# A change to a kernel

A Trainium2 kernel in raw Bass. Each change is traced through the code before it is run; then its result is given, and at the end why.

## The inputs

The reference program's inputs, by name, type and shape:

~~~text
x: float32 [4, 512, 128]
ctx_1024: float32 [4, 77, 128]
L0_ffn_gate_w: float32 [128, 8]
L0_ffn_bias: float32 [8]
L0_ffn_up_w: float32 [8, 128, 512]
L0_ffn_up_b: float32 [8, 512]
L0_ffn_down_w: float32 [8, 512, 128]
L0_ffn_down_b: float32 [8, 128]
L0_ffn_sw_up: float32 [128, 512]
L0_ffn_sb_up: float32 [512]
L0_ffn_sw_down: float32 [512, 128]
L0_ffn_sb_down: float32 [128]
~~~

## The kernel

This version passes the check below. Parts that the changes do not touch are left out, as marked.

~~~python
from contextlib import ExitStack
import concourse.bass as bass
from concourse import mybir
F32 = mybir.dt.float32
F16 = mybir.dt.float16
U32 = mybir.dt.uint32
ALU = mybir.AluOpType
ACT = mybir.ActivationFunctionType
AX_X = mybir.AxisListType.X
P = 128
B, S, H = 4, 512, 128
SMALL = 77
TILES = B * S // P
TPB = S // P
BLOCKS = 16
W = S // BLOCKS
STEPS = SMALL + BLOCKS - 1
LANES = B * BLOCKS
CHUNKS = 4
CHUNK = STEPS // CHUNKS
PAD = BLOCKS - 1
ROWS = SMALL + 2 * PAD
BIG = 1e30
EPS = 1e-5
E, TOP = 8, 2
I = 4 * H
NCH = I // P
SLOTS = 3
EXPERT_TILES = -(-((TOP * B * S + E * (P - 1)) // P) // SLOTS) * SLOTS
ROUNDS = EXPERT_TILES // SLOTS
WSCALE = 256.0
OUT_SCALE = 0.1
def build(nc, x, ctx_in, gate_w, gate_b, up_w, up_b, down_w, down_b, sw_up, sb_up, sw_down, sb_down, out):
    with ExitStack() as stack:
        def sb(name, shape, dt=F32):
            return stack.enter_context(nc.sbuf_tensor(name, shape, dt))
        def sem(name):
            return stack.enter_context(nc.semaphore(name))
        banks = [stack.enter_context(nc.psum_tensor(f"bank{i}", [P, 512], F32)) for i in range(8)]
        arena_a = sb("arena_a", [P, STEPS * (W + 1)])
        arena_b = sb("arena_b", [P, (STEPS + 1) * (W + 1)])
        arena_c = sb("arena_c", [P, STEPS * (W + 1)])
        arena_d = sb("arena_d", [P, STEPS * (W + 2)])
# ... lines 44 to 47 left out
        arena_e = sb("arena_e", [P, STEPS * W])
        arena_f = sb("arena_f", [P, STEPS * (W + 1)])
        arena_g = sb("arena_g", [P, (STEPS + 1) * (W + 1)])
        up = arena_e[0:LANES, :].rearrange("l (s w) -> l s w", w=W)
# ... lines 52 to 61 left out
        ident = sb("ident", [P, P])
# ... lines 63 to 78 left out
        up_hi = sb("up_hi", [P, (E + 1) * I], F16)
        up_lo = sb("up_lo", [P, (E + 1) * I], F16)
        down_hi = sb("down_hi", [P, (E + 1) * I], F16)
        down_lo = sb("down_lo", [P, (E + 1) * I], F16)
# ... lines 83 to 86 left out
        bias_ld = sb("bias_ld", [64, I])
        bias_hi = sb("bias_hi", [64, I], F16)
        bias_rows = sb("bias_rows", [P, I], F16)
        expert_sel = sb("expert_sel", [P, E * P], F16)
        sb_upT = sb("sb_upT", [P, NCH])
        down_b_all = sb("down_b_all", [E + 1, H])
        rank_key = sb("rank_key", [P, E])
# ... lines 94 to 106 left out
        before = sb("before", [P, P], F16)
        ones16 = sb("ones16", [P, P], F16)
        carry_on = sb("carry_on", [P, E, TILES])
        thresholds = sb("thresholds", [P, TILES])
        tile_no = sb("tile_no", [1, EXPERT_TILES])
        in_tile = sb("in_tile", [P, E, TILES])
        running = sb("running", [P, E, TILES])
        offset = sb("offset", [P, E, TILES])
        exceeds = sb("exceeds", [P, E, TILES])
        tiles_of = sb("tiles_of", [P, E])
        tiles_upto = sb("tiles_upto", [P, E])
        tiles_before = sb("tiles_before", [P, E])
# ... lines 119 to 123 left out
        tile_expert = sb("tile_expert", [1, EXPERT_TILES], U32)
        yT_hi = arena_a[:, 0:TILES * P // 2].bitcast(F16)
        yT_lo = arena_a[:, TILES * P // 2:TILES * P].bitcast(F16)
# ... lines 127 to 129 left out
        def within(arena, start, shape, dt=F32):
            n = 1
            for m in shape:
                n *= m
            n = n // 2 if dt == F16 else n
            view = arena[:, start:start + n]
            view = view.bitcast(F16) if dt == F16 else view
            names = " ".join("abc"[:len(shape)])
            sizes = dict(zip("abc", shape))
            return view.rearrange(f"p ({names}) -> p {names}", **sizes), start + n
        x_flat = x_sb[:].rearrange("p n d -> p (n d)")
        yT_flat = yT[:].rearrange("p b s -> p (b s)")
        total, at = within(x_flat, 0, (2, TPB, H))
        result, at = within(x_flat, at, (2, TPB, H))
        hid, at = within(yT_flat, 0, (SLOTS, I))
        x_row, at = within(yT_flat, at, (SLOTS, H))
        shared_hi, at = within(arena_e, 0, (2, NCH, S), F16)
        y_row, at = within(arena_e, at, (SLOTS, H))
        xT_hi, at = within(arena_e, at, (SLOTS, P), F16)
        xT_lo, at = within(arena_e, at, (SLOTS, P), F16)
        shared_lo, at = within(arena_f, 0, (2, NCH, S), F16)
        hid_hi, at = within(arena_f, at, (SLOTS, I), F16)
        hid_lo, at = within(arena_g, 0, (SLOTS, I), F16)
        shared_g, at = within(arena_g, at, (2, S))
        zeros = sb("zeros", [P, H])
        peak = sb("peak", [P, B, TPB])
        peak_eps = sb("peak_eps", [P, B, TPB])
        inv_peak = sb("inv_peak", [P, B, TPB])
        dist_dram = nc.dram_tensor("dist_dram", (B, ROWS, S), F32, kind="Internal")
        path_dram = nc.dram_tensor("path_dram", (B, ROWS, S), F32, kind="Internal")
        sorted_dram = nc.dram_tensor("sorted_dram", (EXPERT_TILES * P, H), F32, kind="Internal")
        expert_dram = nc.dram_tensor("expert_dram", (EXPERT_TILES * P, H), F32, kind="Internal")
        x_in = [sem(f"x_in{b}") for b in range(B)]
        ctx_ld = sem("ctx_ld")
        small_ld = sem("small_ld")
# ... lines 165 to 168 left out
        ffn_const_ready = sem("ffn_const_ready")
        pool_step = sem("pool_step")
# ... lines 171 to 219 left out
        gatesT_ready = sem("gatesT_ready")
        slots_ready = sem("slots_ready")
        table_ready = sem("table_ready")
        zeroed = sem("zeroed")
        scattered = sem("scattered")
        x_row_in = [sem(f"x_row_in{k}") for k in range(SLOTS)]
        xT_in_psum = sem("xT_in_psum")
        xT_hi_ready = sem("xT_hi_ready")
        xT_ready = sem("xT_ready")
        up_done = sem("up_done")
        gelu_done = sem("gelu_done")
        hid_hi_ready = sem("hid_hi_ready")
        hid_ready = sem("hid_ready")
        y_done = sem("y_done")
        y_row_ready = sem("y_row_ready")
        y_row_out = [sem(f"y_row_out{k}") for k in range(SLOTS)]
        s_up_done = sem("s_up_done")
# ... lines 237 to 245 left out
        out_done = [sem(f"out_done{i}") for i in range(2)]
        x_tiles = x.rearrange("b (n p) d -> b p n d", p=P)
        out_tiles = out.rearrange("b (n p) d -> b p n d", p=P)
        UP_BANK, XT_BANK, Y_BANK, S_UP_BANK, S_DOWN_BANK = 0, 3, 4, 5, 7
        def batch_tiles(b):
            return slice(b * TPB, (b + 1) * TPB)
        def skewed(dram, b, s0, s1):
            last = BLOCKS - 1
            return bass.AP(tensor=dram, offset=(b * ROWS + PAD + s0 - last) * S + last * W,
                           ap=[[S - W, BLOCKS], [S, s1 - s0], [1, W]])
        block = stack.enter_context(nc.Block())
        @block.sync
        def _(sp):
# ... lines 259 to 280 left out
            with nc.allow_non_contiguous_dma(reason="512 numbers, once"):
                sp.dma_start(sb_upT[:], sb_up.rearrange("(c p) -> p c", p=P)).then_inc(small_ld, 16)
            sp.wait_ge(ffn_const_ready, 1)
            sp.dma_start(sorted_dram.ap().rearrange("(j p) d -> p j d", p=P),
                         zeros[:].unsqueeze(1).to_broadcast([P, EXPERT_TILES, H])).then_inc(zeroed, 16)
            for e in range(E + 1):
                for m in range(2):
                    n = 2 * e + m
                    if n >= 2:
                        sp.wait_ge(halves_lo, n - 1)
                    if m == 0:
                        sp.dma_start(stage[:, 0, :], up_w[e] if e < E else sw_up).then_inc(stage_ld[0], 16)
                    else:
                        src = down_w[e] if e < E else sw_down
# ... lines 295 to 302 left out
            sp.wait_ge(path_out, 16 * B * CHUNKS)
            for b in range(B):
                sp.dma_start(path_rows[:, b, :], path_dram.ap()[b, PAD:PAD + SMALL, :]).then_inc(rows_in[b], 16)
            def load(j, k):
                sp.dma_start(x_row[:, k, :], sorted_dram.ap()[bass.ds(j * P, P), :]).then_inc(x_row_in[k], 16)
            def store(j, k):
                sp.wait_ge(y_row_ready, j + 1)
                sp.dma_start(expert_dram.ap()[bass.ds(j * P, P), :], y_row[:, k, :]).then_inc(y_row_out[k], 16)
            sp.wait_ge(scattered, 16 * TOP * TILES)
            for k in range(SLOTS):
                load(k, k)
            for k in range(SLOTS):
                sp.wait_ge(xT_in_psum, k + 1)
                load(SLOTS + k, k)
                if k == 2:
                    store(0, 0)
            with sp.Fori(1, ROUNDS - 1) as i:
                for k in range(SLOTS):
                    sp.wait_ge(xT_in_psum, i * SLOTS + (k + 1))
                    load(i * SLOTS + (k + SLOTS), k)
                    store(i * SLOTS + (k - 2), (k - 2) % SLOTS)
            for j in range(EXPERT_TILES - SLOTS - 2, EXPERT_TILES):
                store(j, j % SLOTS)
            for b in range(B):
                sp.wait_ge(result_ready, b + 1)
# ... lines 328 to 331 left out
        def _(pool):
            pool.memset(ident[:], 0.0).then_inc(pool_step, 1)
            pool.memset(ones[:], 1.0)
            pool.memset(eps[:], EPS)
# ... lines 336 to 353 left out
            pool.memset(before[:], 1.0)
            pool.memset(ones16[:], 1.0)
            pool.memset(carry_on[:], 1.0)
            pool.iota(thresholds[:], pattern=[[P, TILES]], base=0, channel_multiplier=0,
                      allow_small_or_imprecise_dtypes=True)
            pool.iota(tile_no[:], pattern=[[1, EXPERT_TILES]], base=0, channel_multiplier=0,
                      allow_small_or_imprecise_dtypes=True).then_inc(pool_step, 1)
            pool.wait_ge(pool_step, 3)
            pool.memset(carry_on[:, :, 0], 0.0)
            pool.affine_select(out=before[:], in_=before[:], compare_op=ALU.is_ge, fill=0.0, base=-1,
                               pattern=[[1, P]], channel_multiplier=-1)
            sel = expert_sel[:].rearrange("p (e t) -> p e t", e=E)
            pool.affine_select(out=sel, in_=sel, compare_op=ALU.not_equal, fill=1.0, base=0,
                               pattern=[[-1, E], [0, P]], channel_multiplier=1).then_inc(pool_step, 1)
            pool.wait_ge(pool_step, 4)
            pool.affine_select(out=sel, in_=sel, compare_op=ALU.not_equal, fill=1.0, base=-32,
                               pattern=[[-1, E], [0, P]], channel_multiplier=1).then_inc(ffn_const_ready, 1)
            pool.wait_ge(small_hi, 1)
            pool.tensor_tensor(bias_rows[32:32 + E, :], bias_ld[32:32 + E, :], bias_hi[32:32 + E, :], ALU.subtract
                               ).then_inc(pool_step, 1)
            pool.wait_ge(pool_step, 5)
            pool.tensor_tensor(gate_lo[:], gate_ld[:], gate_hi[:], ALU.subtract).then_inc(weights_ready, 1)
            for e in range(E + 1):
                cols = slice(e * I, (e + 1) * I)
                for m, (hi, lo) in enumerate(((up_hi, up_lo), (down_hi, down_lo))):
                    pool.wait_ge(halves_hi, 2 * e + m + 1)
                    pool.tensor_tensor(lo[:, cols], stage[:, m, :], hi[:, cols], ALU.subtract).then_inc(halves_lo, 1)
            pool.wait_ge(zeroed, 16)
            pool.wait_ge(slots_ready, 1)
            for t in range(TILES):
# ... lines 384 to 397 left out
        def _(act):
# ... lines 399 to 444 left out
            for b in range(B):
                act.activation(gatesT[:, b * S:(b + 1) * S], banks[b][0:E + 1, :], ACT.Copy).then_inc(gatesT_ready, 1)
            def shared_pair(q):
                for n in range(2 * q * NCH, (2 * q + 2) * NCH):
                    act.wait_ge(s_up_done, n + 1)
                    if n >= 2:
                        act.wait_ge(s_hid_ready, n - 1)
                    act.activation(shared_g[:, n % 2, :], banks[S_UP_BANK + n % 2][:], ACT.Gelu,
                                   bias=sb_upT[:, n % NCH:n % NCH + 1], scale=1.0 / WSCALE).then_inc(s_gelu_done, 1)
            def x_high(j, k):
                act.wait_ge(xT_in_psum, j + 1)
                act.activation(xT_hi[:, k, :], banks[XT_BANK][:, 0:P], ACT.Copy).then_inc(xT_hi_ready, 1)
            def gelu(j, k, first=False):
                act.wait_ge(up_done, j + 1)
                if not first:
                    act.wait_ge(hid_ready, j - 2)
                act.activation(hid[:, k, :], banks[UP_BANK + k][:], ACT.Gelu, scale=1.0 / WSCALE
                               ).then_inc(gelu_done, 1)
            def y_copy(j, k, i, first=False):
                act.wait_ge(y_done, j + 1)
                if not first:
                    act.wait_ge(y_row_out[k], i * 16)
                act.activation(y_row[:, k, :], banks[Y_BANK][:, 0:H], ACT.Copy).then_inc(y_row_ready, 1)
            shared_pair(0)
            x_high(0, 0)
            x_high(1, 1)
            for k in range(SLOTS):
                gelu(k, k, first=True)
                x_high(k + 2, (k + 2) % SLOTS)
                if k == 2:
                    y_copy(0, 0, 0, first=True)
            for j in range(SLOTS, 2 * SLOTS):
                gelu(j, j % SLOTS)
                x_high(j + 2, (j + 2) % SLOTS)
                y_copy(j - 2, (j - 2) % SLOTS, 1, first=(j - 2 < SLOTS))
            with act.Fori(2, ROUNDS - 1) as i:
                for k in range(SLOTS):
                    j = i * SLOTS + k
                    gelu(j, k)
                    x_high(j + 2, (k + 2) % SLOTS)
                    y_copy(j - 2, (k - 2) % SLOTS, i - 1 if k < 2 else i)
            for j in range(EXPERT_TILES - SLOTS, EXPERT_TILES + 2):
                if j < EXPERT_TILES:
                    gelu(j, j % SLOTS)
                if j + 2 < EXPERT_TILES:
                    x_high(j + 2, (j + 2) % SLOTS)
                y_copy(j - 2, (j - 2) % SLOTS, (j - 2) // SLOTS)
            shared_pair(1)
        @block.tensor
        def _(pe):
            pe.wait_ge(const_ready, 1)
            pe.wait_ge(ctx_ld, 16)
            for b in range(B):
                mm = pe.transpose(banks[7][:, b * SMALL:(b + 1) * SMALL], ctx_sb[:, b, :], ident[0:SMALL, 0:SMALL])
            mm.then_inc(ctxT_in_psum, 1)
            for b in range(B):
                for n in range(TPB):
# ... lines 502 to 537 left out
            for t in range(TILES):
                mm = pe.transpose(banks[t // TPB][0:E + 1, t % TPB * P:(t % TPB + 1) * P], gates[:, t, :], ident[:])
            mm.then_inc(gatesT_in_psum, 1)
            pe.wait_ge(halves_lo, 2 * (E + 1))
            pe.wait_ge(slots_ready, 1)
            def three_passes(o, a_hi, a_lo, b_hi, b_lo, start, stop):
                pe.matmul(o, a_hi, b_hi, start=start, stop=False)
                pe.matmul(o, a_hi, b_lo, start=False, stop=False)
                return pe.matmul(o, a_lo, b_hi, start=False, stop=stop)
            def shared_up(b):
                for c in range(NCH):
                    n = b * NCH + c
                    if n >= 2:
                        pe.wait_ge(s_gelu_done, n - 1)
                    w = slice(E * I + c * P, E * I + (c + 1) * P)
                    t = slice(b * S, (b + 1) * S)
                    three_passes(banks[S_UP_BANK + n % 2][:], up_hi[:, w], up_lo[:, w], yT_hi[:, t], yT_lo[:, t],
                                 True, True).then_inc(s_up_done, 1)
            def shared_down(b):
                pe.wait_ge(s_hid_ready, (b + 1) * NCH)
                pe.wait_ge(gatesT_ready, B)
                if b:
                    pe.wait_ge(acc_ready, b)
                for n in range(TPB):
                    o = banks[S_DOWN_BANK][:, n * H:(n + 1) * H]
                    t = b * TPB + n
                    pe.matmul(o, gatesT[:, t * P:(t + 1) * P], down_b_all[:], start=True, stop=False)
                    for c in range(NCH):
                        w = slice(E * I + c * P, E * I + (c + 1) * P)
                        h = slice(n * P, (n + 1) * P)
                        mm = three_passes(o, shared_hi[:, b % 2, c, h], shared_lo[:, b % 2, c, h],
                                          down_hi[:, w], down_lo[:, w], False, c == NCH - 1)
                mm.then_inc(s_down_done, 1)
            def shared_pair(q):
                for b in (2 * q, 2 * q + 1):
                    shared_up(b)
                for b in (2 * q, 2 * q + 1):
                    shared_down(b)
            def turn(j, k, r):
                pe.wait_ge(x_row_in[k], (r + 1) * 16)
                pe.transpose(banks[XT_BANK][:, 0:P], x_row[:, k, :], ident[:]).then_inc(xT_in_psum, 1)
            def expert(j):
                return pe.value_load(tile_expert[0:1, bass.ds(j, 1)], min_val=0, max_val=E - 1)
            def up(j, k, first=False):
                e = expert(j)
                pe.wait_ge(xT_ready, j + 1)
                if not first:
                    pe.wait_ge(gelu_done, j - 2)
                for c in range(NCH):
                    o = banks[UP_BANK + k][:, c * P:(c + 1) * P]
                    pe.matmul(o, bias_rows[:, c * P:(c + 1) * P], expert_sel[:, bass.ts(e, P)], start=True, stop=False)
                    w = bass.ds(e * I + c * P, P)
                    mm = three_passes(o, up_hi[:, w], up_lo[:, w], xT_hi[:, k, :], xT_lo[:, k, :], False, True)
                mm.then_inc(up_done, 1)
            def down(j, k, first=False):
                e = expert(j)
                pe.wait_ge(hid_ready, j + 1)
                if not first:
                    pe.wait_ge(y_row_ready, j)
                for c in range(NCH):
                    w = bass.ds(e * I + c * P, P)
                    h = slice(c * P, (c + 1) * P)
                    mm = three_passes(banks[Y_BANK][:, 0:H], hid_hi[:, k, h], hid_lo[:, k, h], down_hi[:, w],
                                      down_lo[:, w], c == 0, c == NCH - 1)
                mm.then_inc(y_done, 1)
            def later_turn(j, k, r):
                pe.wait_ge(xT_ready, j)
                turn(j, k, r)
            shared_pair(0)
            pe.wait_ge(table_ready, 1)
            turn(0, 0, 0)
            later_turn(1, 1, 0)
            for j in range(SLOTS):
                up(j, j, first=True)
                later_turn(j + 2, (j + 2) % SLOTS, (j + 2) // SLOTS)
                if j == 2:
                    down(0, 0, first=True)
            with pe.Fori(1, ROUNDS - 1) as i:
                for k in range(SLOTS):
                    j = i * SLOTS + k
                    up(j, k)
                    later_turn(j + 2, (k + 2) % SLOTS, i if k == 0 else i + 1)
                    down(j - 2, (k - 2) % SLOTS)
            for j in range(EXPERT_TILES - SLOTS, EXPERT_TILES + 2):
                if j < EXPERT_TILES:
                    up(j, j % SLOTS)
                if j + 2 < EXPERT_TILES:
                    later_turn(j + 2, (j + 2) % SLOTS, (j + 2) // SLOTS)
                down(j - 2, (j - 2) % SLOTS)
            shared_pair(1)
        @block.vector
        def _(dve):
            def norm_stats(src, b, stats_sem, var_sem):
                for n in range(b * TPB, (b + 1) * TPB):
                    ins = dve.bn_stats(stats[:, n, :], src[:, n, :])
                ins.then_inc(stats_sem, 1)
                dve.wait_ge(stats_sem, b + 1)
                for n in range(b * TPB, (b + 1) * TPB):
                    ins = dve.bn_aggr(mv[:, n, :], stats[:, n, :])
                ins.then_inc(var_sem, 1)
            def norm_apply(src, b, sd_sem, rstd_sem, y_sem):
                t = batch_tiles(b)
                dve.wait_ge(sd_sem, b + 1)
                dve.reciprocal(rstd[:, t], sd[:, t]).then_inc(rstd_sem, 1)
                dve.wait_ge(rstd_sem, b + 1)
                for n in range(b * TPB, (b + 1) * TPB):
                    ins = dve.tensor_scalar(y[:, n, :], src[:, n, :], mv[:, n, 0:1], rstd[:, n:n + 1],
                                            ALU.subtract, ALU.mult)
                    if y_sem is y_ready:
                        ins.then_inc(y_sem, 1)
                if y_sem is not y_ready:
                    ins.then_inc(y_sem, 1)
# ... lines 650 to 722 left out
            for b in range(B):
                dve.wait_ge(y2T_hi_ready, b + 1)
                dve.tensor_tensor(yT_lo[:, b * S:(b + 1) * S], banks[4 + b][:], yT_hi[:, b * S:(b + 1) * S],
                                  ALU.subtract).then_inc(y2T_lo_ready, 1)
            def per_tile(v):
                return v.unsqueeze(2).to_broadcast([P, TILES, E])
            def per_expert(v):
                return v.unsqueeze(1).to_broadcast([P, TILES, E])
            def each_tile(v):
                return v.unsqueeze(2).to_broadcast([P, E, TILES])
            steps = [0]
            def routed(ins):
                steps[0] += 1
                ins.then_inc(route, 1)
                dve.wait_ge(route, steps[0])
            dve.wait_ge(logits_in_psum, 1)
            dve.scalar_tensor_tensor(logits[:], banks[0][:, 0:TILES * E].rearrange("p (n e) -> p n e", e=E),
                                     1.0 / WSCALE, per_expert(gate_b_sb[:]), ALU.mult, ALU.add).then_inc(logits_ready, 1)
            dve.wait_ge(score_ready, 1)
            for k, sc in enumerate((score, score2)):
# ... lines 743 to 747 left out
                if k == 0:
                    routed(dve.scalar_tensor_tensor(score2[:], pick[:, 0], -4.0, score[:], ALU.mult, ALU.add))
            dve.tensor_tensor(picked[:], pick[:, 0], pick[:, 1], ALU.add).then_inc(picked_ready, 1)
            routed(dve.scalar_tensor_tensor(denom[:], top[:, 0, :], 1e-6, top[:, 1, :], ALU.add, ALU.add))
            routed(dve.reciprocal(denom[:], denom[:]))
# ... lines 753 to 756 left out
            routed(dve.tensor_tensor_scan(running[:].rearrange("p e n -> p (e n)"),
                                          carry_on[:].rearrange("p e n -> p (e n)"),
                                          in_tile[:].rearrange("p e n -> p (e n)"), 0.0, ALU.mult, ALU.add))
            routed(dve.tensor_tensor(exceeds[:], each_tile(running[:, :, TILES - 1]),
                                     thresholds[:].unsqueeze(1).to_broadcast([P, E, TILES]), ALU.is_gt))
            routed(dve.tensor_tensor(offset[:], running[:], in_tile[:], ALU.subtract))
            routed(dve.tensor_reduce(tiles_of[:], exceeds[:], AX_X, ALU.add))
            routed(dve.tensor_tensor_scan(tiles_upto[:], ones[:, 0:E], tiles_of[:], 0.0, ALU.mult, ALU.add))
            routed(dve.tensor_tensor(tiles_before[:], tiles_upto[:], tiles_of[:], ALU.subtract))
            routed(dve.scalar_tensor_tensor(offset[:], each_tile(tiles_before[:]), float(P), offset[:], ALU.mult, ALU.add))
            routed(dve.tensor_tensor(place[:], banks[4][:, 0:P].rearrange("p (n e) -> p n e", e=E),
                                     offset[:].rearrange("p e n -> p n e"), ALU.add))
            for k in range(TOP):
# ... lines 770 to 772 left out
            for k in range(TOP):
                routed(dve.scalar_tensor_tensor(part[:, k], pick[:, k], WSCALE, per_tile(weight[:, k, :]),
                                                ALU.mult, ALU.mult))
            dve.tensor_tensor(gates[:, :, 0:E], part[:, 0], part[:, 1], ALU.add).then_inc(gates_ready, 1)
            routed(dve.tensor_tensor(past[:], tiles_upto[0:1, :].unsqueeze(1).to_broadcast([1, EXPERT_TILES, E]),
                                     tile_no[:].unsqueeze(2).to_broadcast([1, EXPERT_TILES, E]), ALU.is_le))
            routed(dve.tensor_reduce(tile_expert_f[:], past[:], AX_X, ALU.add))
            dve.tensor_scalar(tile_expert[:], tile_expert_f[:], float(E - 1), None, ALU.min).then_inc(table_ready, 1)
            def shared_pair(q):
                for b in (2 * q, 2 * q + 1):
                    for c in range(NCH):
                        n = b * NCH + c
                        dve.wait_ge(s_gelu_done, n + 1)
                        if b >= 2:
                            dve.wait_ge(s_down_done, b - 1)
                        dve.tensor_copy(shared_hi[:, b % 2, c, :], shared_g[:, n % 2, :]).then_inc(s_hi_ready, 1)
                        dve.wait_ge(s_hi_ready, n + 1)
                        dve.tensor_tensor(shared_lo[:, b % 2, c, :], shared_g[:, n % 2, :], shared_hi[:, b % 2, c, :],
                                          ALU.subtract).then_inc(s_hid_ready, 1)
                for b in (2 * q, 2 * q + 1):
                    dve.wait_ge(s_down_done, b + 1)
                    dve.tensor_copy(acc[:, b * TPB * H:(b + 1) * TPB * H], banks[S_DOWN_BANK][:]).then_inc(acc_ready, 1)
            def x_low(j, k):
                dve.wait_ge(xT_hi_ready, j + 1)
                dve.tensor_tensor(xT_lo[:, k, :], banks[XT_BANK][:, 0:P], xT_hi[:, k, :], ALU.subtract
                                  ).then_inc(xT_ready, 1)
            def hidden_halves(j, k, first=False):
                dve.wait_ge(gelu_done, j + 1)
                if not first:
                    dve.wait_ge(y_done, j - 2)
                dve.tensor_copy(hid_hi[:, k, :], hid[:, k, :]).then_inc(hid_hi_ready, 1)
                dve.wait_ge(hid_hi_ready, j + 1)
                dve.tensor_tensor(hid_lo[:, k, :], hid[:, k, :], hid_hi[:, k, :], ALU.subtract).then_inc(hid_ready, 1)
            shared_pair(0)
            x_low(0, 0)
            x_low(1, 1)
            for j in range(SLOTS):
                hidden_halves(j, j, first=True)
                x_low(j + 2, (j + 2) % SLOTS)
            with dve.Fori(1, ROUNDS - 1) as i:
                for k in range(SLOTS):
                    hidden_halves(i * SLOTS + k, k)
                    x_low(i * SLOTS + (k + 2), (k + 2) % SLOTS)
            for j in range(EXPERT_TILES - SLOTS, EXPERT_TILES):
                hidden_halves(j, j % SLOTS)
                if j + 2 < EXPERT_TILES:
                    x_low(j + 2, (j + 2) % SLOTS)
            shared_pair(1)
            for b in range(B):
                tot, tsteps = total[:, b % 2], b * TOP * TPB
                dve.wait_ge(acc_ready, b + 1)
                dve.wait_ge(gather_in[b], 16 * TOP * TPB)
                for k in range(TOP):
                    if k:
# ... lines 827 to 849 left out
_INS = ["x", "ctx_1024"] + ["L0_ffn_" + n for n in ("gate_w", "bias", "up_w", "up_b", "down_w", "down_b",
                                                   "sw_up", "sb_up", "sw_down", "sb_down")]
def kernel(**inputs):
# ... lines 853 to 857 left out
    for name in _INS:
        a = np.ascontiguousarray(inputs[name])
        arrays[f"in_{name}"] = a
        args.append(nc.dram_tensor(f"in_{name}", a.shape, mybir.dt.from_np(a.dtype), kind="ExternalInput").ap())
    args.append(nc.dram_tensor("out_0", (B, S, H), F32, kind="ExternalOutput").ap())
# ... lines 863 to 866 left out
~~~

## The check

Each version is built for the chip and then run in the instruction-level simulator with its race detector on. The run must end, and the outputs must be finite and agree with the reference within bounds. A version can fail by a data race, a semaphore race, a deadlock, NaN or inf, wrong values, a read of memory that it has not written, or a refusal by the build. The simulator fills memory that was never written with NaN and refuses most reads of bytes that still belong to an earlier tile.

## Change 1, to the kernel above

~~~diff
--- before.py
+++ after.py
@@ -25,8 +25,12 @@
 E, TOP = 8, 2
 I = 4 * H
 NCH = I // P
-SLOTS = 3
-EXPERT_TILES = -(-((TOP * B * S + E * (P - 1)) // P) // SLOTS) * SLOTS
+SLOTS = 2
+HALVES = 2
+ET = 2 * P
+PARTS = ET // P
+TILES_EACH = B * S // ET
+EXPERT_TILES = -(-((TOP * B * S + E * (ET - 1)) // ET) // SLOTS) * SLOTS
 ROUNDS = EXPERT_TILES // SLOTS
 WSCALE = 256.0
 OUT_SCALE = 0.1
@@ -87,7 +91,7 @@
         bias_ld = sb("bias_ld", [64, I])
         bias_hi = sb("bias_hi", [64, I], F16)
         bias_rows = sb("bias_rows", [P, I], F16)
-        expert_sel = sb("expert_sel", [P, E * P], F16)
+        expert_sel = sb("expert_sel", [P, E * ET], F16)
         sb_upT = sb("sb_upT", [P, NCH])
         down_b_all = sb("down_b_all", [E + 1, H])
         rank_key = sb("rank_key", [P, E])
@@ -107,12 +111,12 @@
         before = sb("before", [P, P], F16)
         ones16 = sb("ones16", [P, P], F16)
         carry_on = sb("carry_on", [P, E, TILES])
-        thresholds = sb("thresholds", [P, TILES])
+        thresholds = sb("thresholds", [P, TILES_EACH])
         tile_no = sb("tile_no", [1, EXPERT_TILES])
         in_tile = sb("in_tile", [P, E, TILES])
         running = sb("running", [P, E, TILES])
         offset = sb("offset", [P, E, TILES])
-        exceeds = sb("exceeds", [P, E, TILES])
+        exceeds = sb("exceeds", [P, E, TILES_EACH])
         tiles_of = sb("tiles_of", [P, E])
         tiles_upto = sb("tiles_upto", [P, E])
         tiles_before = sb("tiles_before", [P, E])
@@ -141,15 +145,15 @@
         yT_flat = yT[:].rearrange("p b s -> p (b s)")
         total, at = within(x_flat, 0, (2, TPB, H))
         result, at = within(x_flat, at, (2, TPB, H))
-        hid, at = within(yT_flat, 0, (SLOTS, I))
-        x_row, at = within(yT_flat, at, (SLOTS, H))
+        hid, at = within(yT_flat, 0, (SLOTS, HALVES, I * PARTS // HALVES))
         shared_hi, at = within(arena_e, 0, (2, NCH, S), F16)
-        y_row, at = within(arena_e, at, (SLOTS, H))
-        xT_hi, at = within(arena_e, at, (SLOTS, P), F16)
-        xT_lo, at = within(arena_e, at, (SLOTS, P), F16)
+        y_row, at = within(arena_e, at, (SLOTS, PARTS, H))
+        xT_hi, at = within(arena_e, at, (SLOTS, ET), F16)
+        xT_lo, at = within(arena_a, TILES * P, (SLOTS, ET), F16)
         shared_lo, at = within(arena_f, 0, (2, NCH, S), F16)
-        hid_hi, at = within(arena_f, at, (SLOTS, I), F16)
-        hid_lo, at = within(arena_g, 0, (SLOTS, I), F16)
+        x_row, at = within(arena_f, at, (SLOTS, PARTS, H))
+        hid_hi, at = within(arena_d, TILES * H, (SLOTS, HALVES, I * PARTS // HALVES), F16)
+        hid_lo, at = within(arena_g, 0, (SLOTS, HALVES, I * PARTS // HALVES), F16)
         shared_g, at = within(arena_g, at, (2, S))
         zeros = sb("zeros", [P, H])
         peak = sb("peak", [P, B, TPB])
@@ -157,8 +161,8 @@
         inv_peak = sb("inv_peak", [P, B, TPB])
         dist_dram = nc.dram_tensor("dist_dram", (B, ROWS, S), F32, kind="Internal")
         path_dram = nc.dram_tensor("path_dram", (B, ROWS, S), F32, kind="Internal")
-        sorted_dram = nc.dram_tensor("sorted_dram", (EXPERT_TILES * P, H), F32, kind="Internal")
-        expert_dram = nc.dram_tensor("expert_dram", (EXPERT_TILES * P, H), F32, kind="Internal")
+        sorted_dram = nc.dram_tensor("sorted_dram", (EXPERT_TILES * ET, H), F32, kind="Internal")
+        expert_dram = nc.dram_tensor("expert_dram", (EXPERT_TILES * ET, H), F32, kind="Internal")
         x_in = [sem(f"x_in{b}") for b in range(B)]
         ctx_ld = sem("ctx_ld")
         small_ld = sem("small_ld")
@@ -246,7 +250,8 @@
         out_done = [sem(f"out_done{i}") for i in range(2)]
         x_tiles = x.rearrange("b (n p) d -> b p n d", p=P)
         out_tiles = out.rearrange("b (n p) d -> b p n d", p=P)
-        UP_BANK, XT_BANK, Y_BANK, S_UP_BANK, S_DOWN_BANK = 0, 3, 4, 5, 7
+        UP_BANK, XT_BANK, Y_BANK, S_UP_BANK, S_DOWN_BANK = 0, 4, 5, 6, 7
+        S_UP_BANKS = 3, 6
         def batch_tiles(b):
             return slice(b * TPB, (b + 1) * TPB)
         def skewed(dram, b, s0, s1):
@@ -282,7 +287,7 @@
                 sp.dma_start(sb_upT[:], sb_up.rearrange("(c p) -> p c", p=P)).then_inc(small_ld, 16)
             sp.wait_ge(ffn_const_ready, 1)
             sp.dma_start(sorted_dram.ap().rearrange("(j p) d -> p j d", p=P),
-                         zeros[:].unsqueeze(1).to_broadcast([P, EXPERT_TILES, H])).then_inc(zeroed, 16)
+                         zeros[:].unsqueeze(1).to_broadcast([P, EXPERT_TILES * PARTS, H])).then_inc(zeroed, 16)
             for e in range(E + 1):
                 for m in range(2):
                     n = 2 * e + m
@@ -303,25 +308,25 @@
             sp.wait_ge(path_out, 16 * B * CHUNKS)
             for b in range(B):
                 sp.dma_start(path_rows[:, b, :], path_dram.ap()[b, PAD:PAD + SMALL, :]).then_inc(rows_in[b], 16)
+            def rows(dram, j):
+                return dram.ap()[bass.ds(j * ET, ET), :].rearrange("(n p) d -> p n d", p=P)
             def load(j, k):
-                sp.dma_start(x_row[:, k, :], sorted_dram.ap()[bass.ds(j * P, P), :]).then_inc(x_row_in[k], 16)
+                sp.dma_start(x_row[:, k], rows(sorted_dram, j)).then_inc(x_row_in[k], 16)
             def store(j, k):
                 sp.wait_ge(y_row_ready, j + 1)
-                sp.dma_start(expert_dram.ap()[bass.ds(j * P, P), :], y_row[:, k, :]).then_inc(y_row_out[k], 16)
+                sp.dma_start(rows(expert_dram, j), y_row[:, k]).then_inc(y_row_out[k], 16)
             sp.wait_ge(scattered, 16 * TOP * TILES)
             for k in range(SLOTS):
                 load(k, k)
             for k in range(SLOTS):
                 sp.wait_ge(xT_in_psum, k + 1)
                 load(SLOTS + k, k)
-                if k == 2:
-                    store(0, 0)
             with sp.Fori(1, ROUNDS - 1) as i:
                 for k in range(SLOTS):
                     sp.wait_ge(xT_in_psum, i * SLOTS + (k + 1))
                     load(i * SLOTS + (k + SLOTS), k)
-                    store(i * SLOTS + (k - 2), (k - 2) % SLOTS)
-            for j in range(EXPERT_TILES - SLOTS - 2, EXPERT_TILES):
+                    store(i * SLOTS + (k - SLOTS), k)
+            for j in range(EXPERT_TILES - 2 * SLOTS, EXPERT_TILES):
                 store(j, j % SLOTS)
             for b in range(B):
                 sp.wait_ge(result_ready, b + 1)
@@ -354,7 +359,7 @@
             pool.memset(before[:], 1.0)
             pool.memset(ones16[:], 1.0)
             pool.memset(carry_on[:], 1.0)
-            pool.iota(thresholds[:], pattern=[[P, TILES]], base=0, channel_multiplier=0,
+            pool.iota(thresholds[:], pattern=[[ET, TILES_EACH]], base=0, channel_multiplier=0,
                       allow_small_or_imprecise_dtypes=True)
             pool.iota(tile_no[:], pattern=[[1, EXPERT_TILES]], base=0, channel_multiplier=0,
                       allow_small_or_imprecise_dtypes=True).then_inc(pool_step, 1)
@@ -364,10 +369,10 @@
                                pattern=[[1, P]], channel_multiplier=-1)
             sel = expert_sel[:].rearrange("p (e t) -> p e t", e=E)
             pool.affine_select(out=sel, in_=sel, compare_op=ALU.not_equal, fill=1.0, base=0,
-                               pattern=[[-1, E], [0, P]], channel_multiplier=1).then_inc(pool_step, 1)
+                               pattern=[[-1, E], [0, ET]], channel_multiplier=1).then_inc(pool_step, 1)
             pool.wait_ge(pool_step, 4)
             pool.affine_select(out=sel, in_=sel, compare_op=ALU.not_equal, fill=1.0, base=-32,
-                               pattern=[[-1, E], [0, P]], channel_multiplier=1).then_inc(ffn_const_ready, 1)
+                               pattern=[[-1, E], [0, ET]], channel_multiplier=1).then_inc(ffn_const_ready, 1)
             pool.wait_ge(small_hi, 1)
             pool.tensor_tensor(bias_rows[32:32 + E, :], bias_ld[32:32 + E, :], bias_hi[32:32 + E, :], ALU.subtract
                                ).then_inc(pool_step, 1)
@@ -449,46 +454,46 @@
                     act.wait_ge(s_up_done, n + 1)
                     if n >= 2:
                         act.wait_ge(s_hid_ready, n - 1)
-                    act.activation(shared_g[:, n % 2, :], banks[S_UP_BANK + n % 2][:], ACT.Gelu,
+                    act.activation(shared_g[:, n % 2, :], banks[S_UP_BANKS[n % 2]][:], ACT.Gelu,
                                    bias=sb_upT[:, n % NCH:n % NCH + 1], scale=1.0 / WSCALE).then_inc(s_gelu_done, 1)
             def x_high(j, k):
                 act.wait_ge(xT_in_psum, j + 1)
-                act.activation(xT_hi[:, k, :], banks[XT_BANK][:, 0:P], ACT.Copy).then_inc(xT_hi_ready, 1)
+                act.activation(xT_hi[:, k, :], banks[XT_BANK][:, 0:ET], ACT.Copy).then_inc(xT_hi_ready, 1)
             def gelu(j, k, first=False):
-                act.wait_ge(up_done, j + 1)
-                if not first:
-                    act.wait_ge(hid_ready, j - 2)
-                act.activation(hid[:, k, :], banks[UP_BANK + k][:], ACT.Gelu, scale=1.0 / WSCALE
-                               ).then_inc(gelu_done, 1)
+                for m in range(HALVES):
+                    act.wait_ge(up_done, j * HALVES + (m + 1))
+                    if not first:
+                        act.wait_ge(hid_ready, j * HALVES + (m + 1 - SLOTS * HALVES))
+                    act.activation(hid[:, k, m, :], banks[UP_BANK + HALVES * k + m][:], ACT.Gelu, scale=1.0 / WSCALE
+                                   ).then_inc(gelu_done, 1)
             def y_copy(j, k, i, first=False):
                 act.wait_ge(y_done, j + 1)
                 if not first:
                     act.wait_ge(y_row_out[k], i * 16)
-                act.activation(y_row[:, k, :], banks[Y_BANK][:, 0:H], ACT.Copy).then_inc(y_row_ready, 1)
+                act.activation(y_row[:, k].rearrange("p n d -> p (n d)"), banks[Y_BANK][:, 0:PARTS * H], ACT.Copy
+                               ).then_inc(y_row_ready, 1)
             shared_pair(0)
-            x_high(0, 0)
-            x_high(1, 1)
+            for k in range(SLOTS):
+                x_high(k, k)
             for k in range(SLOTS):
                 gelu(k, k, first=True)
-                x_high(k + 2, (k + 2) % SLOTS)
-                if k == 2:
-                    y_copy(0, 0, 0, first=True)
-            for j in range(SLOTS, 2 * SLOTS):
-                gelu(j, j % SLOTS)
-                x_high(j + 2, (j + 2) % SLOTS)
-                y_copy(j - 2, (j - 2) % SLOTS, 1, first=(j - 2 < SLOTS))
+                x_high(k + SLOTS, k)
+            for k in range(SLOTS):
+                y_copy(k, k, 0, first=True)
+                gelu(SLOTS + k, k)
+                x_high(2 * SLOTS + k, k)
             with act.Fori(2, ROUNDS - 1) as i:
                 for k in range(SLOTS):
                     j = i * SLOTS + k
+                    y_copy(j - SLOTS, k, i - 1)
                     gelu(j, k)
-                    x_high(j + 2, (k + 2) % SLOTS)
-                    y_copy(j - 2, (k - 2) % SLOTS, i - 1 if k < 2 else i)
-            for j in range(EXPERT_TILES - SLOTS, EXPERT_TILES + 2):
-                if j < EXPERT_TILES:
-                    gelu(j, j % SLOTS)
-                if j + 2 < EXPERT_TILES:
-                    x_high(j + 2, (j + 2) % SLOTS)
-                y_copy(j - 2, (j - 2) % SLOTS, (j - 2) // SLOTS)
+                    x_high(j + SLOTS, k)
+            for k in range(SLOTS):
+                j = EXPERT_TILES - SLOTS + k
+                y_copy(j - SLOTS, k, ROUNDS - 2)
+                gelu(j, k)
+            for k in range(SLOTS):
+                y_copy(EXPERT_TILES - SLOTS + k, k, ROUNDS - 1)
             shared_pair(1)
         @block.tensor
         def _(pe):
@@ -547,15 +552,16 @@
             def shared_up(b):
                 for c in range(NCH):
                     n = b * NCH + c
+                    if n == 1:
+                        pe.wait_ge(gatesT_ready, B)
                     if n >= 2:
                         pe.wait_ge(s_gelu_done, n - 1)
                     w = slice(E * I + c * P, E * I + (c + 1) * P)
                     t = slice(b * S, (b + 1) * S)
-                    three_passes(banks[S_UP_BANK + n % 2][:], up_hi[:, w], up_lo[:, w], yT_hi[:, t], yT_lo[:, t],
+                    three_passes(banks[S_UP_BANKS[n % 2]][:], up_hi[:, w], up_lo[:, w], yT_hi[:, t], yT_lo[:, t],
                                  True, True).then_inc(s_up_done, 1)
             def shared_down(b):
                 pe.wait_ge(s_hid_ready, (b + 1) * NCH)
-                pe.wait_ge(gatesT_ready, B)
                 if b:
                     pe.wait_ge(acc_ready, b)
                 for n in range(TPB):
@@ -573,57 +579,64 @@
                     shared_up(b)
                 for b in (2 * q, 2 * q + 1):
                     shared_down(b)
-            def turn(j, k, r):
+            expert_reg = [pe.alloc_register(f"expert{k}") for k in range(SLOTS)]
+            def turn(j, k, r, first=False):
                 pe.wait_ge(x_row_in[k], (r + 1) * 16)
-                pe.transpose(banks[XT_BANK][:, 0:P], x_row[:, k, :], ident[:]).then_inc(xT_in_psum, 1)
-            def expert(j):
-                return pe.value_load(tile_expert[0:1, bass.ds(j, 1)], min_val=0, max_val=E - 1)
+                if not first:
+                    pe.wait_ge(xT_ready, j)
+                for n in range(PARTS):
+                    mm = pe.transpose(banks[XT_BANK][:, n * P:(n + 1) * P], x_row[:, k, n, :], ident[:])
+                mm.then_inc(xT_in_psum, 1)
             def up(j, k, first=False):
-                e = expert(j)
+                pe.reg_load(expert_reg[k], tile_expert[0:1, bass.ds(j, 1)])
+                e = pe.snap(expert_reg[k], min_val=0, max_val=E - 1)
                 pe.wait_ge(xT_ready, j + 1)
-                if not first:
-                    pe.wait_ge(gelu_done, j - 2)
-                for c in range(NCH):
-                    o = banks[UP_BANK + k][:, c * P:(c + 1) * P]
-                    pe.matmul(o, bias_rows[:, c * P:(c + 1) * P], expert_sel[:, bass.ts(e, P)], start=True, stop=False)
-                    w = bass.ds(e * I + c * P, P)
-                    mm = three_passes(o, up_hi[:, w], up_lo[:, w], xT_hi[:, k, :], xT_lo[:, k, :], False, True)
-                mm.then_inc(up_done, 1)
+                for m in range(HALVES):
+                    if not first:
+                        pe.wait_ge(gelu_done, j * HALVES + (m + 1 - SLOTS * HALVES))
+                    for q in range(NCH // HALVES):
+                        c = m * (NCH // HALVES) + q
+                        o = banks[UP_BANK + HALVES * k + m][:, q * ET:(q + 1) * ET]
+                        pe.matmul(o, bias_rows[:, c * P:(c + 1) * P], expert_sel[:, bass.ts(e, ET)],
+                                  start=True, stop=False)
+                        w = bass.ds(e * I + c * P, P)
+                        mm = three_passes(o, up_hi[:, w], up_lo[:, w], xT_hi[:, k, :], xT_lo[:, k, :], False, True)
+                    mm.then_inc(up_done, 1)
             def down(j, k, first=False):
-                e = expert(j)
-                pe.wait_ge(hid_ready, j + 1)
+                e = pe.snap(expert_reg[k], min_val=0, max_val=E - 1)
+                pe.wait_ge(hid_ready, j * HALVES + HALVES)
                 if not first:
                     pe.wait_ge(y_row_ready, j)
-                for c in range(NCH):
-                    w = bass.ds(e * I + c * P, P)
-                    h = slice(c * P, (c + 1) * P)
-                    mm = three_passes(banks[Y_BANK][:, 0:H], hid_hi[:, k, h], hid_lo[:, k, h], down_hi[:, w],
-                                      down_lo[:, w], c == 0, c == NCH - 1)
+                for n in range(PARTS):
+                    for c in range(NCH):
+                        w = bass.ds(e * I + c * P, P)
+                        m, q = c // (NCH // HALVES), c % (NCH // HALVES)
+                        h = slice(q * ET + n * P, q * ET + (n + 1) * P)
+                        mm = three_passes(banks[Y_BANK][:, n * H:(n + 1) * H], hid_hi[:, k, m, h], hid_lo[:, k, m, h],
+                                          down_hi[:, w], down_lo[:, w], c == 0, c == NCH - 1)
                 mm.then_inc(y_done, 1)
-            def later_turn(j, k, r):
-                pe.wait_ge(xT_ready, j)
-                turn(j, k, r)
             shared_pair(0)
             pe.wait_ge(table_ready, 1)
-            turn(0, 0, 0)
-            later_turn(1, 1, 0)
-            for j in range(SLOTS):
-                up(j, j, first=True)
-                later_turn(j + 2, (j + 2) % SLOTS, (j + 2) // SLOTS)
-                if j == 2:
-                    down(0, 0, first=True)
-            with pe.Fori(1, ROUNDS - 1) as i:
+            for k in range(SLOTS):
+                turn(k, k, 0, first=(k == 0))
+            for k in range(SLOTS):
+                up(k, k, first=True)
+                turn(SLOTS + k, k, 1)
+            for k in range(SLOTS):
+                down(k, k, first=(k == 0))
+                up(SLOTS + k, k)
+                turn(2 * SLOTS + k, k, 2)
+            with pe.Fori(2, ROUNDS - 1) as i:
                 for k in range(SLOTS):
                     j = i * SLOTS + k
+                    down(j - SLOTS, k)
                     up(j, k)
-                    later_turn(j + 2, (k + 2) % SLOTS, i if k == 0 else i + 1)
-                    down(j - 2, (k - 2) % SLOTS)
-            for j in range(EXPERT_TILES - SLOTS, EXPERT_TILES + 2):
-                if j < EXPERT_TILES:
-                    up(j, j % SLOTS)
-                if j + 2 < EXPERT_TILES:
-                    later_turn(j + 2, (j + 2) % SLOTS, (j + 2) // SLOTS)
-                down(j - 2, (j - 2) % SLOTS)
+                    turn(j + SLOTS, k, i + 1)
+            for k in range(SLOTS):
+                down(EXPERT_TILES - 2 * SLOTS + k, k)
+                up(EXPERT_TILES - SLOTS + k, k)
+            for k in range(SLOTS):
+                down(EXPERT_TILES - SLOTS + k, k)
             shared_pair(1)
         @block.vector
         def _(dve):
@@ -728,8 +741,8 @@
                 return v.unsqueeze(2).to_broadcast([P, TILES, E])
             def per_expert(v):
                 return v.unsqueeze(1).to_broadcast([P, TILES, E])
-            def each_tile(v):
-                return v.unsqueeze(2).to_broadcast([P, E, TILES])
+            def each_tile(v, n=TILES):
+                return v.unsqueeze(2).to_broadcast([P, E, n])
             steps = [0]
             def routed(ins):
                 steps[0] += 1
@@ -757,13 +770,13 @@
             routed(dve.tensor_tensor_scan(running[:].rearrange("p e n -> p (e n)"),
                                           carry_on[:].rearrange("p e n -> p (e n)"),
                                           in_tile[:].rearrange("p e n -> p (e n)"), 0.0, ALU.mult, ALU.add))
-            routed(dve.tensor_tensor(exceeds[:], each_tile(running[:, :, TILES - 1]),
-                                     thresholds[:].unsqueeze(1).to_broadcast([P, E, TILES]), ALU.is_gt))
+            routed(dve.tensor_tensor(exceeds[:], each_tile(running[:, :, TILES - 1], TILES_EACH),
+                                     thresholds[:].unsqueeze(1).to_broadcast([P, E, TILES_EACH]), ALU.is_gt))
             routed(dve.tensor_tensor(offset[:], running[:], in_tile[:], ALU.subtract))
             routed(dve.tensor_reduce(tiles_of[:], exceeds[:], AX_X, ALU.add))
             routed(dve.tensor_tensor_scan(tiles_upto[:], ones[:, 0:E], tiles_of[:], 0.0, ALU.mult, ALU.add))
             routed(dve.tensor_tensor(tiles_before[:], tiles_upto[:], tiles_of[:], ALU.subtract))
-            routed(dve.scalar_tensor_tensor(offset[:], each_tile(tiles_before[:]), float(P), offset[:], ALU.mult, ALU.add))
+            routed(dve.scalar_tensor_tensor(offset[:], each_tile(tiles_before[:]), float(ET), offset[:], ALU.mult, ALU.add))
             routed(dve.tensor_tensor(place[:], banks[4][:, 0:P].rearrange("p (n e) -> p n e", e=E),
                                      offset[:].rearrange("p e n -> p n e"), ALU.add))
             for k in range(TOP):
@@ -794,29 +807,29 @@
                     dve.tensor_copy(acc[:, b * TPB * H:(b + 1) * TPB * H], banks[S_DOWN_BANK][:]).then_inc(acc_ready, 1)
             def x_low(j, k):
                 dve.wait_ge(xT_hi_ready, j + 1)
-                dve.tensor_tensor(xT_lo[:, k, :], banks[XT_BANK][:, 0:P], xT_hi[:, k, :], ALU.subtract
+                dve.tensor_tensor(xT_lo[:, k, :], banks[XT_BANK][:, 0:ET], xT_hi[:, k, :], ALU.subtract
                                   ).then_inc(xT_ready, 1)
             def hidden_halves(j, k, first=False):
-                dve.wait_ge(gelu_done, j + 1)
-                if not first:
-                    dve.wait_ge(y_done, j - 2)
-                dve.tensor_copy(hid_hi[:, k, :], hid[:, k, :]).then_inc(hid_hi_ready, 1)
-                dve.wait_ge(hid_hi_ready, j + 1)
-                dve.tensor_tensor(hid_lo[:, k, :], hid[:, k, :], hid_hi[:, k, :], ALU.subtract).then_inc(hid_ready, 1)
+                for m in range(HALVES):
+                    dve.wait_ge(gelu_done, j * HALVES + (m + 1))
+                    if m == 0 and not first:
+                        dve.wait_ge(y_done, j - 1)
+                    dve.tensor_copy(hid_hi[:, k, m, :], hid[:, k, m, :]).then_inc(hid_hi_ready, 1)
+                    dve.wait_ge(hid_hi_ready, j * HALVES + (m + 1))
+                    dve.tensor_tensor(hid_lo[:, k, m, :], hid[:, k, m, :], hid_hi[:, k, m, :], ALU.subtract
+                                      ).then_inc(hid_ready, 1)
             shared_pair(0)
-            x_low(0, 0)
-            x_low(1, 1)
-            for j in range(SLOTS):
-                hidden_halves(j, j, first=True)
-                x_low(j + 2, (j + 2) % SLOTS)
+            for k in range(SLOTS):
+                x_low(k, k)
+            for k in range(SLOTS):
+                hidden_halves(k, k, first=True)
+                x_low(SLOTS + k, k)
             with dve.Fori(1, ROUNDS - 1) as i:
                 for k in range(SLOTS):
                     hidden_halves(i * SLOTS + k, k)
-                    x_low(i * SLOTS + (k + 2), (k + 2) % SLOTS)
-            for j in range(EXPERT_TILES - SLOTS, EXPERT_TILES):
-                hidden_halves(j, j % SLOTS)
-                if j + 2 < EXPERT_TILES:
-                    x_low(j + 2, (j + 2) % SLOTS)
+                    x_low(i * SLOTS + (k + SLOTS), k)
+            for k in range(SLOTS):
+                hidden_halves(EXPERT_TILES - SLOTS + k, k)
             shared_pair(1)
             for b in range(B):
                 tot, tsteps = total[:, b % 2], b * TOP * TPB
~~~

### Trace

1. Hunks, in order.
 - Constants: SLOTS 3 to 2, HALVES=2, ET=256, PARTS=2, TILES_EACH=8; EXPERT_TILES and ROUNDS change.
 - `expert_sel`, `thresholds`, `exceeds` are resized.
 - Views: `hid` fills yT, `x_row` moves to arena_f, `hid_hi` to arena_d, `xT_lo` to arena_a.
 - DRAM scratch rows become EXPERT_TILES * ET.
 - PSUM: XT_BANK 4, Y_BANK 5, UP banks 0 to 3, `S_UP_BANKS = 3, 6`.
 - sync: zero fill, `rows`, load/store loops.
 - pool: iota and selector patterns.
 - scalar: `S_UP_BANKS`, two-part `gelu`, new order of `y_copy`.
 - tensor: `gatesT_ready` wait moves from `shared_down` to `shared_up` at `n == 1`; registers per slot; two-part `up`, `down`; new loops.
 - vector: routing with 256-row tiles, two-part `hidden_halves`, loops.

2. Constants. 4096 + 8*255 = 6136; 6136 // 256 = 23, rounded to 24; ROUNDS = 12. Full tiles plus remainders fit because the sum of ceilings is at most 6136/256 rounded down, 23. An expert receives at most 2048 rows; thresholds 0, 256, ..., 1792 count up to 8 tiles. `offset` scales by 256. The numbers agree.

3. Views, in fp32 words. yT has 2048; `hid` takes 2*2*512 = 2048. arena_e has 2944; 2048 + 512 + 256 = 2816. arena_f has 3036; 2048 + 512 = 2560. arena_d has 3128; `hid_hi` spans 2048 to 3072. arena_a has 3036; `xT_lo` spans 2048 to 2304, past `yT_lo`, which ends at 2048. arena_g has 3069; 1024 + 1024 = 2048. All fit. Other views of arenas a and d are partly left out, so their last accesses cannot be checked. `expert_sel` grows by 2 KiB per partition; the total cannot be formed.

4. sync. Zero fill covers 48 blocks of 128 rows, equal to 6144 rows. Loads: 0, 1, then 2, 3 after `xT_in_psum` 1 and 2; the loop runs i = 1..10, loading 4..23 and storing 0..19; the tail stores 20..23. At i=1, k=0: load(4) waits on `xT_in_psum` 3, so turn(2) has read slot 0. `rows` keeps the partition as dim 0. Scatter and gather lines are partly left out.

5. PSUM shapes. `up` writes columns q*256 to q*256+256 of bank 2k+m, 512 columns over both q, one bank. Can the q=1 `start` damage q=0? The Trainium skill (PSUM) says a first matmul clears bits over the bank, not data; q=0's group has already issued its last add, and matmuls finish in program order. `down` uses columns 0..255 of bank 5 the same way, one n after the other. Chunk c maps to m=c//2, q=c%2 in both, so hidden rows match weights.

6. The moved wait. In the old code shared-up used banks 5 and 6, and gates were transposed into banks 0 to 3, so `gatesT_ready` mattered only for `shared_down`'s operand. Now `banks[S_UP_BANKS[n % 2]]` gives bank 3 for n=0 and bank 6 for n=1. Bank 3 holds gates: for t = 12..15, `banks[t // TPB][0:E + 1, ...]` is bank 3, partitions 0 to 8, columns 0 to 511. The scalar engine then reads it: `act.activation(gatesT[:, b * S:(b + 1) * S], banks[b][0:E + 1, :], ACT.Copy)` at b=3, which brings `gatesT_ready` to 4.

7. What orders that read before the n=0 write? On the tensor queue, after `mm.then_inc(gatesT_in_psum, 1)` come `pe.wait_ge(halves_lo, 2 * (E + 1))` and `pe.wait_ge(slots_ready, 1)`, then shared_up(0) with c=0, n=0. The guard reads `if n == 1: pe.wait_ge(gatesT_ready, B)`, so it is skipped at n=0; `n >= 2` is false too. Three passes into all 512 columns and 128 partitions of bank 3 issue.

8. Could `halves_lo` or `slots_ready` carry the order indirectly? `halves_lo` is incremented by pool subtracts, each waiting on `halves_hi`. The maker of `halves_hi` is left out; but the scalar code following the gate copies is printed whole and never increments it, and no printed wait makes pool or vector wait on `gatesT_ready`. Pool reaches its slots wait only after all weight halves. `slots_ready` serves routing: pool awaits it before scattering; its increment is left out, and the printed vector code from `gates_ready` on contains none. Every printed wait on `gatesT_ready` is this one on the tensor queue. Neither wait can therefore follow the b=3 copy.

9. Does timing save it? The copies for b=0, 1, 2 precede b=3 on the scalar queue, while the tensor engine needs only `halves_lo` and `slots_ready`, so its n=0 matmuls can start while bank 3 is still to be read. The Trainium skill (PSUM) says two engines on one bank and quadrant at once collide, and nothing arbitrates. Here the write also replaces the bytes of partitions 0 to 8. The pair is unordered on paper whatever the timing, so a detector has it to report. The wait at n=1 comes one write too late: bank 6, which it covers, holds no gates.

10. Other bank moves. Bank 4 (XT): the vector `place` read precedes `table_ready`, which the tensor queue awaits before turn(0). Bank 5 (Y): its y2T reader is earlier on that vector queue. Bank 3 from up(1, m=1): `shared_down(1)` awaited `s_hid_ready` 8, so shared gelu of n=6 is finished. n=8 in pair 1: down(23) awaited `hid_ready` 48, so the last expert gelu of bank 3 is done.

11. Expert pipeline. First trip: turns 0, 1; up(0), turn(2) after `xT_ready` 2; up(1), turn(3); down(0) after `hid_ready` 2. Middle, j=10: down(8) awaits `hid_ready` 18 and `y_row_ready` 8; up(10) awaits `gelu_done` 17 and 18; hidden_halves(10) awaits `y_done` 9, thus down(8). y_copy(8, 0, 4) awaits `y_row_out[0]` 64, the four earlier stores of slot 0. Last: y_copy(22..23) uses 11 rounds. xT slot reuse: x_high(j+2) awaits turn(j+2), queued after up(j). No cycle appears. `expert_reg[k]` is reloaded in up after down has used it, and snapped anew each time.

12. Weighing. The resizing, counts and loop edges agree. The fault met first is the n=0 shared-up write to bank 3 against the scalar read of the gates there, with no ordering wait. Wrong gate values could follow, but the unordered PSUM access comes first. A data race is expected.

Verdict before the run: it fails with a data race (chance of passing: 4 in 100).

### Result

The version failed with a data race.

~~~text
PsumBankConflict: PSUM bank conflict (core 0): Activation READ(bank3) and the earlier PE WRITE(bank3) both use PSUM bank 3, partitions 0-31, and nothing orders them: the earlier instruction is PE instruction #129 and engine Activation is only synchronized with PE instructions through #126.
Prior Instruction I-1005 :  PE Matmult out=[dt.float32@bank3_set:[[512, 128], [1, 512]]] in=[dt.float16@arena_a_set:[[6072, 128], [1, 512]], dt.float16@up_lo_set+4096:[[4608, 128], [1, 128]]] start_tensor_calc=False stop_tensor_calc=True tile_size=(128, 128) tile_position=(0, 0)  update:S[s_up_done]++1
Current Instruction I-664 : ACT Activation out=[dt.float32@ysqT_set+1536:[[2048, 9], [1, 512]]] in=[dt.float32@bank3_set:[[512, 9], [1, 512]], 0, 1, 0] func=ActivationFunctionType.Copy  update:S[gatesT_ready]++1
~~~

## Trying a fix

Steps 6 to 9 found it: PE #129, I-1005, reads `up_lo_set+4096`, hence c=0, n=0, third pass into bank 3; Activation I-664 writes columns from 1536, hence b=3. The repair can supply `gatesT_ready` 4 before n=0; moving the guard leaves the bank plan intact.

~~~diff
--- before.py
+++ after.py
@@ -553,5 +553,5 @@
                 for c in range(NCH):
                     n = b * NCH + c
-                    if n == 1:
+                    if n == 0:
                         pe.wait_ge(gatesT_ready, B)
                     if n >= 2:
~~~

With the guard at n=0, all four gate copies finish before the first write to bank 3, and queue order carries the wait to n=1 and to `shared_down`. The scalar queue makes those copies before its own `shared_pair(0)`, and they need only transposes already issued, so no cycle arises. The count needed stays 4. The remaining risk is a fault hidden by the first, chiefly in left-out views of arena_a or arena_d; the printed counts and edges agree. Chance of passing: 91 in 100.

The patched version passed the check.

The run confirms the wait at n=0 and shows no second fault; it was not run on a chip. The patch cures the fault. It gives up the overlap of the n=0 passes with the gate copies; giving n=0 a bank without gates would be another place to mend. That the copies "need only transposes already issued" rests partly on left-out scalar lines, so it was likely, not shown. The offset in `up_lo_set+4096` alone gives only c=0, which n=4, 8 and 12 share; that the same instruction reads `arena_a_set` from its start, where `yT_hi` begins, gives b=0 and so n=0.

## Why change 1 failed

The Trainium skill's PSUM page gives the rule: two engines on one bank and the same quadrant need an order. On a chip the matmuls could overwrite unread gates, and the page gives a collision error with wrong reads for a TensorE write against a ScalarE read. The original kept shared-up in banks 5 and 6 and reached its expert writes to banks 0 to 2 only after `shared_down` had waited on `gatesT_ready`.

The trace in hindsight. The forecast of a data race was right. Step 7 decided it, by running n=0 past both `if` lines. Step 6 is too narrow in one claim: that the old wait "mattered only for `shared_down`'s operand". In the original, `shared_pair(0)` precedes `turn(0, 0, 0)` and `up`, so that wait also stood before the transposes into bank 3 and the expert matmuls into banks 0 to 2. It was not their only order: the `s_gelu_done` waits from n=2 on are met by scalar work queued after the gate copies. Step 8 rested partly on left-out lines, among them the makers of `halves_hi` and `slots_ready`; the message, which says that nothing orders the two accesses, settles that neither gives the order. Step 3 left the unprinted uses of arenas a and d open; the patched version keeps those views and met no conflict in the simulator.

To carry over. When a change moves a PSUM output to another bank and a wait to a later iteration, run the first iteration by hand: find who still has to read that bank and whether the wait precedes the very first write to it.
